# A change to a kernel

A Trainium2 kernel in raw Bass. Each change is traced through the code before it is run; then its result is given, and at the end why.

## The inputs

From the reference program:

~~~python
kernel_name = 'mk_adj_preln_d2_adj_r2_79a6ce'
~~~

The reference program's inputs, by name, type and shape:

~~~text
x: float32 [4096, 128]
adj: float32 [4096, 4096]
L0_gnn_W0: float32 [128, 128]
L0_gnn_b0: float32 [128]
L0_gnn_W1: float32 [128, 128]
L0_gnn_b1: float32 [128]
L1_gnn_W: float32 [128, 128]
L1_gnn_b: float32 [128]
~~~

## The kernel

This version passes the check below. Parts that the changes do not touch are left out, as marked.

~~~python
from contextlib import ExitStack
import concourse.bass as bass
from concourse import mybir
ALU = mybir.AluOpType
ACT = mybir.ActivationFunctionType
AX_X = mybir.AxisListType.X
F32 = mybir.dt.float32
F32R = mybir.dt.float32r
U8 = mybir.dt.uint8
U16 = mybir.dt.uint16
I32 = mybir.dt.int32
P = 128
# ... lines 13 to 15 left out
def build(nc, x, adj, W0, b0, W1, b1, Wg, bg, out):
    N, E = x.shape
    assert E == P
    BW = 512
    NB = N // BW
    NJ = N // P
    RT = BW // P
    UNITS = NJ // 2
# ... lines 24 to 28 left out
    SLOTS = 4
    W = E + 1
    assert LOADS == NB * UNITS and NC * RT == UNITS
    x_rows = x.rearrange("(m p a) d -> p m (a d)", p=P, a=2)
    out_rows = out.rearrange("(m p a) d -> p m (a d)", p=P, a=2)
# ... lines 34 to 37 left out
    with ExitStack() as ctx:
# ... lines 39 to 41 left out
        def place(name, shape, dt, offset=None):
            n = SIZE[dt]
            for s in shape[1:]:
                n *= s
            n = -(-n // 32) * 32
            if offset is None:
                offset = at["next"]
                at["next"] += n
            return nc.alloc_sbuf_tensor_at(name, list(shape), dt, offset=offset), offset, offset + n
        adjT, adjT_at, _ = place("adjT", [P, NB, UNITS, BW], U16)
        high, high_at, _ = place("high", [P, N], F32R)
        low, low_at, _ = place("low", [P, N], F32R)
        feat, feat_at, _ = place("feat", [P, NJ, W], F32)
        prob, prob_at, _ = place("prob", [P, 2, 2, BW], F32)
        mixed, mixed_at, _ = place("mixed", [P, RT, W], F32)
        ident, _, _ = place("ident", [P, P], F32)
        ones, _, _ = place("ones", [P, P], F32)
        WgT, _, _ = place("WgT", [P, P], F32)
        tiny_row, _, _ = place("tiny_row", [P, W], F32)
        deg_part, _, _ = place("deg_part", [P, NJ, NC], F32)
        attends, _, _ = place("attends", [P, NJ], F32)
        keeps, _, _ = place("keeps", [P, NJ], F32)
        deg, _, _ = place("deg", [P, NJ], F32)
        dinv, _, _ = place("dinv", [P, NJ], F32)
        norm, _, _ = place("norm", [P, NJ], F32)
        minus_half, _, _ = place("minus_half", [P, NJ], F32)
        rec, _, _ = place("rec", [P, RT], F32)
        share, _, _ = place("share", [P, RT], F32)
        stats, _, _ = place("stats", [P, RT, 6], F32)
        mean_var, _, _ = place("mean_var", [P, RT, 2], F32)
        var_eps, _, _ = place("var_eps", [P, RT], F32)
        rstd, _, _ = place("rstd", [P, RT], F32)
        row_scale, _, _ = place("row_scale", [P, RT], F32)
        row_shift, _, _ = place("row_shift", [P, RT], F32)
        largest, _, _ = place("largest", [P, 1], F32)
        top, _, _ = place("top", [1, 1], F32)
        all_safe, _, _ = place("all_safe", [1, 1], I32)
        own_at = at["next"]
        chunk, _, o = place("chunk", [P, CHUNKS, CC], F32, offset=own_at)
        nat, _, o = place("nat", [P, NATS, CC], U8, offset=o)
        lowT, lowT_at, o = place("lowT", [P, BW], F32R, offset=o)
        square, _, _ = place("square", [P, RT, P], F32, offset=lowT_at)
        W1T_high, _, o = place("W1T_high", [P, P], F32R, offset=o)
        W1T_low, _, o = place("W1T_low", [P, P], F32R, offset=o)
        bias1, _, o = place("bias1", [P, P], F32, offset=o)
        assert o <= nc.sbuf_usable_end, o - nc.sbuf_usable_end
        highT, _, _ = place("highT", [P, BW], F32R, offset=mixed_at)
        z, z_at, o = place("z", [P, NJ, P], F32, offset=own_at)
        x_block, x_block_at, o = place("x_block", [P, RT, P], F32, offset=o)
        assert o <= nc.sbuf_usable_end, o - nc.sbuf_usable_end
        scan = prob[:, 0, :, :]
        row_max, max_all = prob[:, 1, 0, :], prob[:, 1, 1, :]
        feat_total = mixed
# ... lines 95 to 101 stand in the diff
        blk = UNITS * BW * 2
        x_in, _, _ = place("x_in", [P, NJ, P], F32, offset=adjT_at + 7 * blk)
        h_in, _, _ = place("h_in", [P, NJ, P], F32, offset=adjT_at + 6 * blk)
        o = adjT_at + 5 * blk
        w_in, _, o = place("w_in", [P, 3, P], F32, offset=o)
        W0T_high, _, o = place("W0T_high", [P, P], F32R, offset=o)
        W0T_low, _, o = place("W0T_low", [P, P], F32R, offset=o)
        bias0, _, o = place("bias0", [P, P], F32, offset=o)
        x_stats, _, o = place("x_stats", [P, NJ, 6], F32, offset=o)
        x_mv, _, o = place("x_mv", [P, NJ, 2], F32, offset=o)
        x_var, _, o = place("x_var", [P, NJ], F32, offset=o)
        x_std, _, o = place("x_std", [P, NJ], F32, offset=o)
        x_rstd, _, o = place("x_rstd", [P, NJ], F32, offset=o)
        col0, _, o = place("col0", [P, NJ], F32, offset=o)
        col0_set, _, o = place("col0_set", [P, NJ], F32, offset=o)
        col0_sum, _, o = place("col0_sum", [P, 1], F32, offset=o)
        node, _, o = place("node", [P, NJ], I32, offset=o)
        nf_rows, _, o = place("nf_rows", [P, 1], F32, offset=o)
        node_f, _, o = place("node_f", [P, NJ], F32, offset=o)
# ... lines 121 to 123 left out
        pS = bank("pS", [P, 2, 2, BW])
        pAcc = bank("pAcc", [P, 2, BW])
        pTurn = bank("pTurn", [P, BW])
        pMisc = bank("pMisc", [P, BW])
        def sem(name):
            return ctx.enter_context(nc.semaphore(name))
        def each(name, count):
            return [sem(f"{name}{k}") for k in range(count)]
        x_loaded, w_loaded, bias_loaded, col0_loaded = each("x_loaded", 4), sem("w_loaded"), sem("bias_loaded"), sem("col0_loaded")
        zeroed, consts_ready, node_ready = sem("zeroed"), sem("consts_ready"), sem("node_ready")
        x_stats_made, x_means_made, x_var_ready = sem("x_stats_made"), sem("x_means_made"), sem("x_var_ready")
        x_std_ready, x_rstd_ready, h_ready = sem("x_std_ready"), sem("x_rstd_ready"), sem("h_ready")
        w_turned, w_high_ready, w_low_ready = sem("w_turned"), sem("w_high_ready"), sem("w_low_ready")
        h_turned, high_ready, low_ready = sem("h_turned"), sem("high_ready"), sem("low_ready")
        col0_step, col0_counted, col0_total, nf_ready, rows_ready = (sem("col0_step"), sem("col0_counted"), sem("col0_total"),
                                                                     sem("nf_ready"), sem("rows_ready"))
        feat_made, feat_ready, feat_totalled = each("feat_made", 2), each("feat_ready", 2), each("feat_totalled", 2)
        tiny_made, tiny_ready, feat_ones = each("tiny_made", 2), each("tiny_ready", 2), sem("feat_ones")
        chunk_loaded, cast_done, mask_landed = each("chunk_loaded", CHUNKS), sem("cast_done"), each("mask_landed", RT)
        scores_ready, exp_ready, prob_ready, prob_used = (each("scores_ready", 2), each("exp_ready", 2),
# ... lines 144 to 150 stand in the diff
                                                                  sem("max_spread"), sem("shifted"))
        x_block_loaded, x1_made, x1_stored = sem("x_block_loaded"), sem("x1_made"), sem("x1_stored")
        x1_stats, x1_means, x1_var, x1_rstd = sem("x1_stats"), sem("x1_means"), sem("x1_var"), sem("x1_rstd")
        scale_ready, shift_ready, z_ready = sem("scale_ready"), sem("shift_ready"), sem("z_ready")
        self_loops = sem("self_loops")
        x1_loaded, bg_loaded, x1_biased = sem("x1_loaded"), sem("bg_loaded"), sem("x1_biased")
        z_high_ready, z_low_ready = sem("z_high_ready"), sem("z_low_ready")
        wide_by_dve, wide_by_act, adj_used = sem("wide_by_dve"), sem("wide_by_act"), sem("adj_used")
        agg_kept, res_made, res_ready, res_stored = sem("agg_kept"), sem("res_made"), sem("res_ready"), each("res_stored", 2)
        LN = 4
# ... lines 161 to 167 stand in the diff
        def load_of(k):
            b, c, tt = k // UNITS, k % UNITS // RT, k % RT
            return b, c, tt
# ... lines 171 to 186 stand in the diff
            with eng.If(safe == 1):
                plain()
            with eng.Else():
# ... lines 190 to 194 left out
        def _(sp):
            def load_adj(k):
                b, c, tt = load_of(k)
                t = RT * b + tt
                wait(sp, cast_done, k - CHUNKS + 1)
                sp.dma_start(chunk[:, k % CHUNKS, :], adj_rows[t // 2, t % 2, :, c * CC:(c + 1) * CC])\
                    .then_inc(chunk_loaded[k % CHUNKS], 16)
            def turn_adj(k):
                b, c, tt = load_of(k)
                sp.wait_ge(cast_done, k + 1)
                if k == 5 * UNITS:
                    sp.wait_ge(rows_ready, 1)
                    sp.wait_ge(feat_ready[0], GROUPS)
                sp.dma_start_transpose(adjT[:, b, RT * c:RT * (c + 1), tt * P:(tt + 1) * P], nat[:, k % NATS, :].bitcast(U16))\
                    .then_inc(mask_landed[tt], 16)
            def store_h1(b):
                cols = slice(b * BW, (b + 1) * BW)
                sp.wait_ge(h1_high, b + 1)
                sp.dma_start(hiT_dram[:, cols], highT[:, :].bitcast(F32)).then_inc(h1_stored, 16)
                sp.wait_ge(h1_low, b + 1)
                sp.dma_start(loT_dram[:, cols], lowT[:, :].bitcast(F32)).then_inc(h1_stored, 16)
            for k in range(CHUNKS):
                load_adj(k)
            for k in range(LOADS):
                turn_adj(k)
                if k + CHUNKS < LOADS:
                    load_adj(k + CHUNKS)
# ... lines 222 to 231 stand in the diff
                if b == 0:
                    sp.wait_ge(feat_ready[1], GROUPS)
                    sp.wait_ge(cast_done, LOADS)
                wait(sp, x1_stored, 16 * b)
                wait(sp, z_ready, b)
                sp.dma_start(x_block[:, :, :].rearrange("p (m a) d -> p m (a d)", a=2), x_rows[:, 2 * b:2 * b + 2, :])\
                    .then_inc(x_block_loaded, 16)
            def store_x1(b):
                sp.wait_ge(x1_made, b + 1)
                sp.dma_start(x1_dram[:, RT * b:RT * (b + 1), :], x_block[:, :, :]).then_inc(x1_stored, 16)
            for b in range(NB):
                load_x(b)
                store_x1(b)
            sp.wait_ge(x1_stored, 16 * NB)
            sp.wait_ge(prob_used[1], NB * UNITS)
# ... lines 247 to 258 stand in the diff
            nc.gpsimd.memset(ones[:, :], 1.0).then_inc(consts_ready, 1)
            pool.wait_ge(zeroed, 1)
            nc.gpsimd.affine_select(out=ident[:, :], in_=ident[:, :], compare_op=ALU.not_equal, fill=1.0, base=0,
# ... lines 262 to 268 left out
            def total_feat(L):
                pool.wait_ge(feat_ready[L], GROUPS)
                if L == 1:
                    pool.wait_ge(epi_step[0], NB * EPI[0])
                    pool.wait_ge(h1_turned, NB)
                for grp in range(1, GROUPS):
                    wait(pool, feat_totalled[L], grp - 1)
# ... lines 276 to 278 left out
            def root_x1(b):
                pool.wait_ge(x1_var, b + 1)
                wait(pool, shift_ready, b)
# ... lines 282 to 293 left out
            nc.gpsimd.tensor_tensor(dinv[:, :], deg[:, :], minus_half[:, :], ALU.pow).then_inc(dinv_ready, 1)
# ... lines 295 to 304 left out
        def _(act):
# ... lines 306 to 310 left out
            for row, b in ((bias0, b0), (bias1, b1)):
                act.dma_start(row[:, :], b.rearrange("(a d) -> a d", a=1).broadcast_to([P, P])).then_inc(bias_loaded, 16)
            def cast_adj(k):
                b, c, tt = load_of(k)
# ... lines 315 to 320 left out
            def x_root(k):
                act.wait_ge(x_var_ready, k + 1)
                tiles = slice(LT * k, LT * (k + 1))
                nc.scalar.activation(x_std[:, tiles], x_var[:, tiles], ACT.Sqrt).then_inc(x_std_ready, 1)
            def high_of_x(grp):
                act.wait_ge(h_turned, grp + 1)
                nc.scalar.activation(high[:, grp * BW:(grp + 1) * BW], group_bank(grp), ACT.Relu).then_inc(high_ready, 1)
# ... lines 328 to 330 left out
            nc.scalar.activation(W0T_high[:, :], pMisc[:, 0:P], ACT.Copy).then_inc(w_high_ready, 1)
            nc.scalar.activation(W1T_high[:, :], pMisc[:, P:2 * P], ACT.Copy).then_inc(w_high_ready, 1)
            nc.scalar.activation(WgT[:, :], pMisc[:, 2 * P:3 * P], ACT.Copy).then_inc(w_high_ready, 1)
# ... lines 334 to 349 left out
            def keep_acc(L, b):
                act.wait_ge(prob_used[L], (b + 1) * UNITS)
                if L == 0:
                    wait(act, h1_stored, 32 * b)
                    wait(act, h1_low, b)
                else:
                    wait(act, x1_made, b)
                if b == 0:
                    act.wait_ge(tiny_ready[L], 1)
                nc.scalar.activation(mixed[:, :, :].rearrange("p (k t) d -> p k (t d)", k=2), pAcc[:, :, 0:2 * W],
                                     ACT.Copy).then_inc(acc_kept[L], 1)
            def high_of_h1(b):
                act.wait_ge(h1_turned, b + 1)
                act.wait_ge(epi_step[0], b * EPI[0] + 6)
                if b == NB - 1:
# ... lines 365 to 375 stand in the diff
                        if u == 0 and b > 0:
                            keep_acc(L, b - 1)
                        if L == 0 and g + LEAD < LOADS:
# ... lines 379 to 384 stand in the diff
            high_of_h1(NB - 1)
            def guarded():
                for b in range(NB):
                    for u in range(UNITS):
                        act.wait_ge(shifted, b * UNITS + u + 1)
# ... lines 390 to 423 stand in the diff
                tiles = range(LT * k, LT * (k + 1))
                dve.wait_ge(x_loaded[k], 16)
                for t in tiles:
                    last = nc.vector.bn_stats(x_stats[:, t, :], x_in[:, t, :])
                last.then_inc(x_stats_made, 1)
                dve.wait_ge(x_stats_made, k + 1)
                for t in tiles:
                    last = nc.vector.bn_aggr(x_mv[:, t, :], x_stats[:, t, :])
                last.then_inc(x_means_made, 1)
                dve.wait_ge(x_means_made, k + 1)
                sl = slice(tiles[0], tiles[-1] + 1)
                nc.vector.tensor_scalar(x_var[:, sl], x_mv[:, sl, 1], EPS_LN, None, ALU.add).then_inc(x_var_ready, 1)
            def x_normal(k):
                tiles = range(LT * k, LT * (k + 1))
                sl = slice(tiles[0], tiles[-1] + 1)
# ... lines 439 to 441 left out
                for t in tiles:
                    last = nc.vector.tensor_scalar(h_in[:, t, :], x_in[:, t, :], x_mv[:, t, 0:1], x_rstd[:, t:t + 1],
                                                   ALU.subtract, ALU.mult)
                last.then_inc(h_ready, 1)
            def low_of_x(grp):
                cols = slice(grp * BW, (grp + 1) * BW)
                dve.wait_ge(high_ready, grp + 1)
                nc.vector.scalar_tensor_tensor(out=low[:, cols], in0=group_bank(grp), scalar=0.0,
                                               in1=high[:, cols].bitcast(F32), op0=ALU.max,
                                               op1=ALU.subtract).then_inc(low_ready, 1)
            def keep_feat(L, grp):
                dve.wait_ge(feat_made[L], grp + 1)
                row = bias0 if L == 0 else bias1
                nc.vector.tensor_tensor(feat[:, RT * grp:RT * (grp + 1), 0:E],
                                        feat_bank(L, grp).rearrange("p (t d) -> p t d", t=RT),
                                        row[:, :].rearrange("p (a d) -> p a d", a=1).broadcast_to([P, RT, P]),
                                        ALU.add).then_inc(feat_ready[L], 1)
# ... lines 459 to 488 left out
            nc.vector.tensor_reduce(col0_sum[:, :], col0_set[:, :], AX_X, ALU.add).then_inc(col0_counted, 1)
# ... lines 490 to 494 left out
            nc.vector.tensor_copy(nf_rows[:, :], pMisc[:, 3 * P:3 * P + 1]).then_inc(nf_ready, 1)
# ... lines 496 to 503 left out
            def epilogue(L, b, step):
                s = epi_step[L]
                done = b * EPI[L]
                tiles = slice(RT * b, RT * (b + 1))
                rows = mixed[:, :, 0:E]
                if step == 0:
                    dve.wait_ge(acc_kept[L], b + 1)
                    dve.wait_ge(tiny_ready[L], 1)
                    dve.wait_ge(rows_ready, 1)
                    nc.vector.tensor_tensor(mixed[:, :, :], mixed[:, :, :],
                                            tiny_row[:, :].rearrange("p (a d) -> p a d", a=1).broadcast_to([P, RT, W]),
                                            ALU.add).then_inc(s, 1)
                elif step == 1:
                    dve.wait_ge(s, done + 1)
                    nc.vector.reciprocal(rec[:, :], mixed[:, :, E]).then_inc(s, 1)
                elif step == 2:
                    dve.wait_ge(s, done + 2)
                    nc.vector.tensor_tensor(share[:, :], rec[:, :], attends[:, tiles], ALU.mult).then_inc(s, 1)
                elif step == 3:
                    dve.wait_ge(s, done + 3)
                    for t in range(RT):
                        last = nc.vector.scalar_tensor_tensor(out=mixed[:, t, 0:E], in0=mixed[:, t, 0:E],
                                                              scalar=share[:, t:t + 1], in1=feat[:, RT * b + t, 0:E],
                                                              op0=ALU.mult, op1=ALU.add)
                    last.then_inc(s, 1)
                elif step == 4:
                    dve.wait_ge(s, done + 4)
                    nc.vector.scalar_tensor_tensor(
                        out=rows, in0=rows, scalar=0.0,
                        in1=keeps[:, tiles].rearrange("p (t a) -> p t a", a=1).broadcast_to([P, RT, E]),
                        op0=ALU.max, op1=ALU.mult).then_inc(s, 1)
            def norms(b, step):
# ... lines 536 to 540 left out
                else:
                    dve.wait_ge(epi_step[0], b * EPI[0] + 6)
                    nc.vector.tensor_reduce(norm[:, RT * b:RT * (b + 1)], square[:, :, :], AX_X, ALU.add)\
                        .then_inc(epi_step[0], 1)
            def low_of_h1(b):
                dve.wait_ge(h1_high, b + 1)
                cols = slice(b * BW, (b + 1) * BW)
                part_high, part_low = (highT[:, :], lowT[:, :]) if b < NB - 1 else (high[:, cols], low[:, cols])
                nc.vector.tensor_tensor(part_low, pTurn[:, :], part_high.bitcast(F32), ALU.subtract).then_inc(h1_low, 1)
            def residual(b):
                dve.wait_ge(epi_step[1], b * EPI[1] + 5)
                dve.wait_ge(x_block_loaded, 16 * (b + 1))
                nc.vector.tensor_tensor(x_block[:, :, :], x_block[:, :, :], mixed[:, :, 0:E], ALU.add).then_inc(x1_made, 1)
            def statistics(b):
                dve.wait_ge(x1_made, b + 1)
                for t in range(RT):
                    last = nc.vector.bn_stats(stats[:, t, :], x_block[:, t, :])
                last.then_inc(x1_stats, 1)
            def means(b):
                dve.wait_ge(x1_stats, b + 1)
                for t in range(RT):
                    last = nc.vector.bn_aggr(mean_var[:, t, :], stats[:, t, :])
                last.then_inc(x1_means, 1)
# ... lines 564 to 575 left out
            def normal(b):
                dve.wait_ge(shift_ready, b + 1)
                for t in range(RT):
                    last = nc.vector.tensor_scalar(z[:, RT * b + t, :], x_block[:, t, :], row_scale[:, t:t + 1],
                                                   row_shift[:, t:t + 1], ALU.mult, ALU.add)
                last.then_inc(z_ready, 1)
            def add_self_loops(b):
                for t in range(RT):
                    diag = adj_tile(b, RT * b + t)[:, t * P:(t + 1) * P]
                    last = nc.vector.tensor_tensor(diag, diag, ident[:, :], ALU.add)
                last.then_inc(self_loops, 1)
            def first_epilogue_at(b, u):
# ... lines 588 to 597 left out
                elif u == 7:
                    low_of_h1(b)
            def second_epilogue_at(b, u):
                if u == 1:
                    for step in range(3):
                        epilogue(1, b, step)
                elif u == 2:
                    epilogue(1, b, 3)
                elif u == 3:
                    epilogue(1, b, 4)
                    residual(b)
                elif u == 4:
                    statistics(b)
                    add_self_loops(b)
                elif u == 5:
                    means(b)
                    variances(b)
                elif u == 10:
                    scales(b)
# ... lines 617 to 622 stand in the diff
                        g = b * UNITS + u
                        if L == 0 and u % RT == 0:
                            for tt in range(RT):
                                dve.wait_ge(mask_landed[tt], 16 * (g // RT + 1))
                        pr = prob[:, u % 2, :, :]
                        dve.wait_ge(exp_ready[L], g + 1)
                        nc.vector.tensor_tensor(pr, pr, adj_unit(b, u), ALU.mult).then_inc(prob_ready[L], 1)
                        if b == 0 and u == 10:
# ... lines 631 to 657 stand in the diff
            nc.vector.tensor_scalar(deg[:, :], deg[:, :], 1.0, None, ALU.add).then_inc(deg_ready, 1)
            def guarded():
                tiny(1)
                for b in range(NB):
                    for u in range(UNITS):
                        g = b * UNITS + u
                        dve.wait_ge(scan_scores, g + 1)
                        if u == 0:
                            wait(dve, prob_used[1], b * UNITS)
                        wait(dve, row_max_step, 2 * g)
                        nc.vector.tensor_tensor(scan, pS[:, u % 2, :, :], adj_unit(b, u), ALU.mult).then_inc(masked, 1)
                        dve.wait_ge(masked, g + 1)
                        if u == 0:
                            wait(dve, max_spread, b)
# ... lines 672 to 677 left out
                    for u in range(UNITS):
                        g = b * UNITS + u
                        dve.wait_ge(scores_ready[1], g + 1)
                        wait(dve, prob_used[1], g)
                        for h in range(2):
                            last = nc.vector.tensor_tensor(scan[:, h, :], pS[:, u % 2, h, :], max_all, ALU.subtract)
                        last.then_inc(shifted, 1)
                        dve.wait_ge(exp_ready[1], g + 1)
                        nc.vector.scalar_tensor_tensor(out=scan, in0=scan, scalar=3e38, in1=adj_unit(b, u),
                                                       op0=ALU.min, op1=ALU.mult).then_inc(prob_ready[1], 1)
# ... lines 688 to 746 stand in the diff
                nc.tensor.matmul(dst, a_high, b_high, start=True, stop=False)
                nc.tensor.matmul(dst, a_high, b_low, start=False, stop=False)
                return nc.tensor.matmul(dst, a_low, b_high, start=False, stop=True)
            def turn_h(grp):
                pe.wait_ge(h_ready, grp // 2 + 1)
                wait(pe, low_ready, grp - 3)
                for t in range(4):
                    mm = nc.tensor.transpose(group_bank(grp)[:, t * P:(t + 1) * P], h_in[:, 4 * grp + t, :], ident[:, :])
                mm.then_inc(h_turned, 1)
            def make_feat(L, grp):
                if L == 0:
                    pe.wait_ge(low_ready, grp + 1)
                elif grp < NB - 1:
# ... lines 760 to 766 stand in the diff
                    mm = product3(feat_bank(L, grp)[:, t * P:(t + 1) * P], high[:, cols], low[:, cols],
                                  WT_high[:, :], WT_low[:, :])
                mm.then_inc(feat_made[L], 1)
            def sum_feat(L):
                pe.wait_ge(feat_totalled[L], GROUPS - 1)
                for t in range(RT):
                    mm = nc.tensor.matmul(pMisc[:, 0:W], ones[:, :], feat_total[:, t, :], start=(t == 0), stop=(t == RT - 1))
                mm.then_inc(tiny_made[L], 1)
            pe.wait_ge(consts_ready, 3)
            pe.wait_ge(w_loaded, 48)
            for k in range(3):
                nc.tensor.transpose(pMisc[:, k * P:(k + 1) * P], w_in[:, k, :], ident[:, :]).then_inc(w_turned, 1)
# ... lines 779 to 781 left out
            make_feat(0, 0)
            make_feat(0, 1)
            turn_h(4)
            turn_h(5)
            make_feat(0, 2)
            make_feat(0, 3)
            turn_h(6)
            turn_h(7)
            for grp in range(4, GROUPS):
                make_feat(0, grp)
            pe.wait_ge(col0_counted, 1)
            nc.tensor.matmul(pMisc[:, 3 * P:3 * P + 1], ones[:, :], col0_sum[:, :], start=True, stop=True)\
                .then_inc(col0_total, 1)
            pe.wait_ge(low_ready, GROUPS)
            pe.wait_ge(feat_ready[0], GROUPS)
            def unit_scores(b, u):
                rows = slice(b * BW, (b + 1) * BW)
                for h in range(2):
# ... lines 800 to 808 stand in the diff
                    wait(pe, acc_kept[L], b)
                for h in range(2):
                    first, last = u == 0 and h == 0, u == UNITS - 1 and h == 1
                    for t in range(RT):
                        mm = nc.tensor.matmul(pAcc[:, t // 2, (t % 2) * W:(t % 2 + 1) * W],
                                              prob[:, buf, h, t * P:(t + 1) * P], feat[:, 2 * u + h, :],
                                              start=(first and t % 2 == 0), stop=(last and t % 2 == 1),
                                              skip_group_check=True)
                mm.then_inc(prob_used[L], 1)
# ... lines 818 to 832 stand in the diff
                        if L == 0 and b > 0 and u == 5:
                            turn_h1(b - 1)
                        mix(L, b, u, u % 2)
            def guarded():
                sum_feat(1)
                for b in range(NB):
                    for u in range(UNITS):
                        g = b * UNITS + u
                        if u < 2:
                            wait(pe, shifted, b * UNITS)
                        else:
                            pe.wait_ge(masked, g - 1)
                        unit_scores(b, u).then_inc(scan_scores, 1)
                    pe.wait_ge(max_spread, b + 1)
                    for u in range(UNITS):
                        if u >= 2:
                            pe.wait_ge(shifted, b * UNITS + u - 1)
# ... lines 850 to 890 stand in the diff
    import numpy as _np
    import concourse.bacc as _bacc
    from concourse import mybir as _mybir
# ... lines 894 to 900 left out
    for i, (shape, dtype) in enumerate(_OUTS):
# ... lines 902 to 906 left out
~~~

## The check

Each version is built for the chip and then run in the instruction-level simulator with its race detector on. The run must end, and the outputs must be finite and agree with the reference within bounds. A version can fail by a data race, a semaphore race, a deadlock, NaN or inf, wrong values, a read of memory that it has not written, or a refusal by the build. The simulator fills memory that was never written with NaN and refuses most reads of bytes that still belong to an earlier tile. The race detector takes semaphore waits and drains, with what follows from them, as order. Queue order serves between TensorE's matmuls and transposes, except in the row-tile case below; on another engine it does not order a compute instruction's write after an earlier compute instruction's read, whatever the distance. It also counts as data races, when nothing orders them, two engines on one PSUM bank and 32-partition quadrant, reads included; two matmuls from different row tiles of one tiling mode into one bank and quadrant; and two Pool instructions in which different Q7 cores both read or both write the same 16 partitions, the cores being counted from each operand's start partition. A wait on an engine's compute instruction covers its earlier compute instructions. Most reads of SBUF or PSUM bytes last written under another tensor's name are refused, padding included.

## Change 1, to the kernel above

~~~diff
--- before.py
+++ after.py
@@ -95,7 +95,7 @@
         z_high, _, _ = place("z_high", [P, NJ, P], F32R, offset=high_at)
         z_low, _, _ = place("z_low", [P, NJ, P], F32R, offset=low_at)
         x1, _, _ = place("x1", [P, NJ, P], F32, offset=feat_at)
-        adj_wide, _, _ = place("adj_wide", [P, SLOTS, BW], F32R, offset=prob_at)
+        adj_wide, _, _ = place("adj_wide", [P, SLOTS, BW], F32R, offset=z_at + 2 * RT * P * 4)
         res, _, _ = place("res", [P, 2, RT, P], F32, offset=z_at)
         bg_all, _, _ = place("bg_all", [P, P], F32, offset=x_block_at)
         aggT, _, _ = place("aggT", [P, BW], F32, offset=mixed_at)
@@ -144,7 +144,7 @@
                                                           each("prob_ready", 2), each("prob_used", 2))
         acc_kept, epi_step = each("acc_kept", 2), each("epi_step", 2)
         h1_turned, h1_high, h1_low, h1_stored = sem("h1_turned"), sem("h1_high"), sem("h1_low"), sem("h1_stored")
-        h1_loaded = each("h1_loaded", NB)
+        h1_loaded, early_scores = each("h1_loaded", NB), sem("early_scores")
         norm_top, norm_turned, norm_row, range_known = sem("norm_top"), sem("norm_turned"), sem("norm_row"), sem("range_known")
         deg_summed, deg_ready, dinv_ready = sem("deg_summed"), sem("deg_ready"), sem("dinv_ready")
         scan_scores, masked, row_max_step, max_spread, shifted = (sem("scan_scores"), sem("masked"), sem("row_max_step"),
@@ -161,7 +161,8 @@
         LT = NJ // LN
         GROUPS = NJ // RT
         EPI = (7, 5)
-        PROJECT, FINISH = 7, 12
+        KEEP, PROJECT, FINISH = 11, 16, 22
+        PROJECT_FIRST, FINISH_FIRST = 4, 9
         def wait(eng, s, value):
             if value > 0:
                 eng.wait_ge(s, value)
@@ -171,16 +172,26 @@
         def group_bank(grp):
             return pS[:, (grp // 2) % 2, grp % 2, :]
         def feat_bank(L, grp):
-            return pAcc[:, grp % 2, :] if L == 0 else group_bank(grp)
+            return pAcc[:, grp % 2, :] if L == 0 else (pMisc[:, :], pTurn[:, :], pMisc[:, :], pAcc[:, 0, :])[grp] if grp < 4 else pAcc[:, 1 - grp % 2, :]
         def adj_unit(b, u):
             return adjT[:, b, u, :].bitcast(U8).rearrange("p (i a) -> p a i", a=2)
         def adj_tile(b, t):
             return adj_unit(b, t // 2)[:, t % 2, :]
-        def wide_on_act(b, t):
-            return t % 4 == 3 if b == 0 else t % 2 == 1
-        def wide_before(b, t):
-            by_act = sum(wide_on_act(bb, tt) for bb in range(b + 1) for tt in range(NJ if bb < b else t))
-            return by_act, b * NJ + t - by_act
+        LATE = NJ - RT
+        AGG = [(b, t) for b in range(2) for t in range(LATE)] + [(b, t) for b in range(2) for t in range(LATE, NJ)]
+        AGG += [(b, t) for b in range(2, NB) for t in range(NJ)]
+        AGG_AT = {bt: k for k, bt in enumerate(AGG)}
+        def wide_on_act(k):
+            return k % 3 != 2 if k < LATE else k % 2 == 1
+        def wide_before(k):
+            by_act = sum(wide_on_act(kk) for kk in range(k))
+            return by_act, k - by_act
+        def split_at(u):
+            return u // 2 - 1 if u % 2 == 1 and u >= 3 else None
+        def agg_bank(b):
+            return pS[:, 0, b % 2, :]
+        def agg_done(b):
+            return AGG_AT[b, NJ - 1] + 1
         def second_attention(eng, plain, guarded):
             eng.wait_ge(range_known, 1)
             safe = eng.value_load(all_safe[0:1, 0:1], min_val=0, max_val=1)
@@ -222,10 +233,10 @@
                 at_unit = k - LEAD
                 if at_unit >= UNITS and at_unit % UNITS == 9:
                     store_h1(at_unit // UNITS - 1)
-            sp.wait_ge(scores_ready[0], NB * UNITS)
-            sp.wait_ge(h1_stored, 32 * (NB - 1))
             for b in range(NB - 1):
                 cols = slice(b * BW, (b + 1) * BW)
+                sp.wait_ge(scores_ready[0], (NB - 1) * UNITS + (RT // 2) * (b + 1))
+                sp.wait_ge(h1_stored, 32 * (NB - 1))
                 sp.dma_start(high[:, cols].bitcast(F32), hiT_dram[:, cols]).then_inc(h1_loaded[b], 16)
                 sp.dma_start(low[:, cols].bitcast(F32), loT_dram[:, cols]).then_inc(h1_loaded[b], 16)
             def load_x(b):
@@ -247,12 +258,17 @@
             sp.dma_start(x1[:, :, :], x1_dram[:, :, :]).then_inc(x1_loaded, 16)
             sp.wait_ge(z_ready, NB)
             sp.dma_start(bg_all[:, :], bg.rearrange("(a d) -> a d", a=1).broadcast_to([P, P])).then_inc(bg_loaded, 16)
-            for b in range(NB):
+            for b in range(NB - 1):
                 sp.wait_ge(res_ready, b + 1)
                 sp.dma_start(out_rows[:, 2 * b:2 * b + 2, :],
                              res[:, b % 2, :, :].rearrange("p (m a) d -> p m (a d)", a=2)).then_inc(res_stored[b % 2], 16)
-            for k in range(2):
-                sp.wait_ge(res_stored[k], 16 * (NB // 2))
+            b = NB - 1
+            for m in range(2):
+                sp.wait_ge(res_ready, NB + m)
+                sp.dma_start(out_rows[:, 2 * b + m, :],
+                             res[:, b % 2, 2 * m:2 * m + 2, :].rearrange("p a d -> p (a d)")).then_inc(res_stored[b % 2], 16)
+            sp.wait_ge(res_stored[0], 16 * (NB // 2))
+            sp.wait_ge(res_stored[1], 16 * (NB // 2 + 1))
         @block.gpsimd
         def _(pool):
             nc.gpsimd.memset(ident[:, :], 0.0).then_inc(zeroed, 1)
@@ -365,11 +381,19 @@
                     act.wait_ge(scores_ready[0], NB * UNITS)
                 dst = highT[:, :] if b < NB - 1 else high[:, b * BW:(b + 1) * BW]
                 nc.scalar.activation(dst, pTurn[:, :], ACT.Copy).then_inc(h1_high, 1)
+            def high_of_z(grp):
+                act.wait_ge(z_ready, grp + 1)
+                act.wait_ge(scores_ready[1], (NB - 1) * UNITS + min((RT // 2) * (grp + 1), UNITS))
+                tiles = slice(RT * grp, RT * (grp + 1))
+                nc.scalar.activation(z_high[:, tiles, :], z[:, tiles, :], ACT.Relu).then_inc(z_high_ready, 1)
             def attention(L):
                 for b in range(NB):
                     for u in range(UNITS):
                         g = b * UNITS + u
-                        act.wait_ge(scores_ready[L], g + 1)
+                        if L == 1 and g < 2:
+                            act.wait_ge(early_scores, g + 1)
+                        else:
+                            act.wait_ge(scores_ready[L], g + 1)
                         wait(act, prob_used[L], g - 1)
                         nc.scalar.activation(prob[:, u % 2, :, :], pS[:, u % 2, :, :], ACT.Exp,
                                              scale=SCALE).then_inc(exp_ready[L], 1)
@@ -379,6 +403,8 @@
                             cast_adj(g + LEAD)
                         if L == 0 and b > 0 and u == 6:
                             high_of_h1(b - 1)
+                        if L == 1 and b == NB - 1 and split_at(u) is not None:
+                            high_of_z(split_at(u))
             act.wait_ge(bias_loaded, 32)
             attention(0)
             keep_acc(0, NB - 1)
@@ -390,34 +416,38 @@
                         nc.scalar.activation(scan, scan, ACT.Exp, scale=SCALE).then_inc(exp_ready[1], 1)
                     if b < NB - 1:
                         keep_acc(1, b)
+                for grp in range(GROUPS - 1):
+                    high_of_z(grp)
             second_attention(act, lambda: attention(1), guarded)
-            keep_acc(1, NB - 1)
-            def high_of_z(grp):
-                act.wait_ge(z_ready, grp + 1)
-                tiles = slice(RT * grp, RT * (grp + 1))
-                nc.scalar.activation(z_high[:, tiles, :], z[:, tiles, :], ACT.Relu).then_inc(z_high_ready, 1)
-            def widen(b, t):
+            def widen(k):
+                b, t = AGG[k]
                 if t // RT == b:
                     act.wait_ge(self_loops, b + 1)
-                wait(act, adj_used, b * NJ + t - SLOTS + 1)
-                nc.scalar.activation(adj_wide[:, t % SLOTS, :], adj_tile(b, t), ACT.Copy).then_inc(wide_by_act, 1)
-            def keep_agg(b):
-                act.wait_ge(adj_used, (b + 1) * NJ)
+                if k < SLOTS:
+                    act.wait_ge(z_low_ready, GROUPS - 2)
+                wait(act, adj_used, k - SLOTS + 1)
+                nc.scalar.activation(adj_wide[:, k % SLOTS, :], adj_tile(b, t), ACT.Copy).then_inc(wide_by_act, 1)
+            def keep_agg(b, half=None):
+                act.wait_ge(adj_used, agg_done(b))
                 wait(act, res_made, b)
-                nc.scalar.activation(aggT[:, :], pAcc[:, b % 2, :], ACT.Copy).then_inc(agg_kept, 1)
-            act.wait_ge(scores_ready[1], NB * UNITS)
-            act.wait_ge(prob_used[1], NB * UNITS)
-            for grp in range(2):
-                high_of_z(grp)
-            for b in range(NB):
-                for t in range(NJ):
-                    if wide_on_act(b, t):
-                        widen(b, t)
-                    if b == 0 and t % RT == 0 and t // RT + 2 < GROUPS:
-                        high_of_z(t // RT + 2)
-                    if b > 0 and t == 1:
-                        keep_agg(b - 1)
-            keep_agg(NB - 1)
+                cols = slice(0, BW) if half is None else slice(half * BW // 2, (half + 1) * BW // 2)
+                nc.scalar.activation(aggT[:, cols], agg_bank(b)[:, cols], ACT.Copy).then_inc(agg_kept, 1)
+            for k in range(2):
+                if wide_on_act(k):
+                    widen(k)
+            keep_acc(1, NB - 1)
+            for k in range(2, NB * NJ):
+                b, t = AGG[k]
+                if wide_on_act(k):
+                    widen(k)
+                if (b, t) == (1, 8):
+                    high_of_z(GROUPS - 1)
+                if b == 2 and t == 1:
+                    keep_agg(0)
+                if b > 1 and t == KEEP:
+                    keep_agg(b - 1)
+            keep_agg(NB - 1, 0)
+            keep_agg(NB - 1, 1)
         @block.vector
         def _(dve):
             def x_variances(k):
@@ -617,6 +647,12 @@
                     shifts(b)
                 elif u == 11:
                     normal(b)
+            def low_of_z(grp):
+                dve.wait_ge(z_high_ready, grp + 1)
+                tiles = slice(RT * grp, RT * (grp + 1))
+                nc.vector.scalar_tensor_tensor(out=z_low[:, tiles, :], in0=z[:, tiles, :], scalar=0.0,
+                                               in1=z_high[:, tiles, :].bitcast(F32), op0=ALU.max,
+                                               op1=ALU.subtract).then_inc(z_low_ready, 1)
             def attention(L):
                 for b in range(NB):
                     for u in range(UNITS):
@@ -631,27 +667,30 @@
                             tiny(L)
                         if b > 0:
                             (first_epilogue_at if L == 0 else second_epilogue_at)(b - 1, u)
+                        if L == 1 and b == NB - 1 and split_at(u) is not None:
+                            low_of_z(split_at(u))
             attention(0)
             dve.wait_ge(prob_used[0], NB * UNITS)
             last = NB - 1
+            for step in range(4):
+                epilogue(0, last, step)
             keep_feat(1, 0)
-            for step in range(3):
-                epilogue(0, last, step)
-            epilogue(0, last, 3)
             epilogue(0, last, 4)
-            keep_feat(1, 1)
             norms(last, 0)
             norms(last, 1)
+            keep_feat(1, 1)
+            dve.wait_ge(epi_step[0], NB * EPI[0])
+            nc.vector.tensor_reduce(largest[:, :], norm[:, :], AX_X, ALU.max).then_inc(norm_top, 1)
             keep_feat(1, 2)
             low_of_h1(last)
-            dve.wait_ge(epi_step[0], NB * EPI[0])
-            nc.vector.tensor_reduce(largest[:, :], norm[:, :], AX_X, ALU.max).then_inc(norm_top, 1)
-            for grp in range(3, GROUPS):
+            for grp in range(3, 6):
                 keep_feat(1, grp)
             dve.wait_ge(norm_turned, 1)
             nc.vector.tensor_reduce(top[:, :], pMisc[0:1, P:2 * P], AX_X, ALU.max).then_inc(norm_row, 1)
             dve.wait_ge(norm_row, 1)
             nc.vector.tensor_scalar(all_safe[:, :], top[:, :], SAFE_SCORE / SCALE, None, ALU.is_le).then_inc(range_known, 1)
+            keep_feat(1, 6)
+            keep_feat(1, 7)
             dve.wait_ge(cast_done, LOADS)
             nc.vector.tensor_reduce(deg[:, :], deg_part[:, :, :], AX_X, ALU.add).then_inc(deg_summed, 1)
             dve.wait_ge(deg_summed, 1)
@@ -688,59 +727,59 @@
                     if b < NB - 1:
                         for u in range(UNITS):
                             second_epilogue_at(b, u)
+                for grp in range(GROUPS - 1):
+                    low_of_z(grp)
             second_attention(dve, lambda: attention(1), guarded)
-            def low_of_z(grp):
-                dve.wait_ge(z_high_ready, grp + 1)
-                tiles = slice(RT * grp, RT * (grp + 1))
-                nc.vector.scalar_tensor_tensor(out=z_low[:, tiles, :], in0=z[:, tiles, :], scalar=0.0,
-                                               in1=z_high[:, tiles, :].bitcast(F32), op0=ALU.max,
-                                               op1=ALU.subtract).then_inc(z_low_ready, 1)
-            def widen(b, t):
+            def widen(k):
+                b, t = AGG[k]
                 if t // RT == b:
                     dve.wait_ge(self_loops, b + 1)
-                wait(dve, adj_used, b * NJ + t - SLOTS + 1)
-                nc.vector.tensor_copy(adj_wide[:, t % SLOTS, :], adj_tile(b, t)).then_inc(wide_by_dve, 1)
-            def finish(b):
-                dve.wait_ge(res_made, b + 1)
+                if k < SLOTS:
+                    dve.wait_ge(z_low_ready, GROUPS - 2)
+                    dve.wait_ge(z_high_ready, GROUPS - 2)
+                wait(dve, adj_used, k - SLOTS + 1)
+                nc.vector.tensor_copy(adj_wide[:, k % SLOTS, :], adj_tile(b, t)).then_inc(wide_by_dve, 1)
+            def finish(b, tiles=range(RT)):
+                dve.wait_ge(res_made, b + 1 + (b == NB - 1 and tiles[0] > 0))
                 dve.wait_ge(x1_biased, NB)
                 wait(dve, res_stored[b % 2], 16 * (b // 2))
-                for t in range(RT):
+                for t in tiles:
                     row = b * RT + t
                     last = nc.vector.scalar_tensor_tensor(
                         out=res[:, b % 2, t, :], in0=pMisc[:, t * P:(t + 1) * P], scalar=dinv[:, row:row + 1],
                         in1=x1[:, row, :], op0=ALU.mult, op1=ALU.add)
                 last.then_inc(res_ready, 1)
-            dve.wait_ge(prob_used[1], NB * UNITS)
-            for t in range(SLOTS - 1):
-                widen(0, t)
-            for step in range(5):
-                epilogue(1, last, step)
-                if step in (0, 3):
-                    low_of_z(step // 3)
-            residual(last)
-            add_self_loops(last)
-            for t in range(NJ):
-                if t >= SLOTS - 1 and not wide_on_act(0, t):
-                    widen(0, t)
-                if t % RT == 1 and 2 <= t // RT + 2 < GROUPS - 1:
-                    low_of_z(t // RT + 2)
-                if t == 4:
+            for k in range(NB * NJ):
+                b, t = AGG[k]
+                if not wide_on_act(k):
+                    widen(k)
+                if k == 2:
+                    for step in range(3):
+                        epilogue(1, last, step)
+                elif k == 5:
+                    epilogue(1, last, 3)
+                elif k == 8:
+                    epilogue(1, last, 4)
+                    residual(last)
+                elif k == 11:
                     statistics(last)
+                elif k == 14:
                     means(last)
                     variances(last)
-                if t == 14:
+                elif k == 17:
+                    add_self_loops(last)
+                elif k == 23:
                     scales(last)
                     shifts(last)
                     normal(last)
-                if t == 22:
+                elif (b, t) == (1, 10):
                     low_of_z(GROUPS - 1)
-            for b in range(1, NB):
-                for t in range(NJ):
-                    if not wide_on_act(b, t):
-                        widen(b, t)
-                    if t == FINISH:
-                        finish(b - 1)
-            finish(NB - 1)
+                if b == 2 and t == FINISH_FIRST:
+                    finish(0)
+                if b > 1 and t == FINISH:
+                    finish(b - 1)
+            finish(NB - 1, range(0, RT // 2))
+            finish(NB - 1, range(RT // 2, RT))
         @block.tensor
         def _(pe):
             def product3(dst, a_high, a_low, b_high, b_low):
@@ -760,7 +799,12 @@
                     pe.wait_ge(h1_loaded[grp], 32)
                 else:
                     pe.wait_ge(h1_low, NB)
-                wait(pe, feat_ready[L], grp - (2 if L == 0 else 4) + 1)
+                if L == 0:
+                    wait(pe, feat_ready[0], grp - 1)
+                else:
+                    if grp == 3:
+                        pe.wait_ge(acc_kept[0], NB)
+                    wait(pe, feat_ready[1], grp - 1)
                 WT_high, WT_low = (W0T_high, W0T_low) if L == 0 else (W1T_high, W1T_low)
                 for t in range(4):
                     cols = slice((RT * grp + t) * P, (RT * grp + t + 1) * P)
@@ -800,9 +844,12 @@
                     cols = slice((2 * u + h) * P, (2 * u + h + 1) * P)
                     mm = product3(pS[:, u % 2, h, :], high[:, cols], low[:, cols], high[:, rows], low[:, rows])
                 return mm
+            def first_scores(g):
+                pe.wait_ge(h1_loaded[0], 32)
+                unit_scores(0, g).then_inc(early_scores, 1)
             def scores(L, g):
                 wait(pe, exp_ready[L], g - 1)
-                unit_scores(g // UNITS, g % UNITS).then_inc(scores_ready[L], 1)
+                unit_scores(g // UNITS, g % UNITS).then_inc(scores_ready[L], 3 if L == 1 and g == 2 else 1)
             def mix(L, b, u, buf):
                 pe.wait_ge(prob_ready[L], b * UNITS + u + 1)
                 if u == 0:
@@ -818,15 +865,18 @@
             def turn_h1(b):
                 pe.wait_ge(epi_step[0], b * EPI[0] + 5)
                 wait(pe, h1_low, b)
+                if b == NB - 1:
+                    pe.wait_ge(feat_ready[1], 2)
                 for t in range(RT):
                     mm = nc.tensor.transpose(pTurn[:, t * P:(t + 1) * P], mixed[:, t, 0:E], ident[:, :])
                 mm.then_inc(h1_turned, 1)
             def attention(L):
-                scores(L, 0)
+                if L == 0:
+                    scores(L, 0)
                 for b in range(NB):
                     for u in range(UNITS):
                         g = b * UNITS + u
-                        if g + 1 < NB * UNITS:
+                        if g + 1 < NB * UNITS and (L == 0 or g > 0):
                             scores(L, g + 1)
                         if b == 0 and u == 8:
                             sum_feat(L)
@@ -850,41 +900,50 @@
                         unit_scores(b, u).then_inc(scores_ready[1], 1)
                         mix(1, b, u, 0)
             attention(0)
+            make_feat(1, 0)
+            make_feat(1, 1)
             pe.wait_ge(exp_ready[0], NB * UNITS)
-            for grp in range(3):
-                make_feat(1, grp)
+            first_scores(0)
+            make_feat(1, 2)
+            make_feat(1, 3)
             turn_h1(NB - 1)
-            for grp in range(3, GROUPS):
-                make_feat(1, grp)
+            make_feat(1, 4)
+            make_feat(1, 5)
+            first_scores(1)
             pe.wait_ge(norm_top, 1)
+            pe.wait_ge(feat_ready[1], 3)
             nc.tensor.transpose(pMisc[0:1, P:2 * P], largest[:, :], ident[:, :]).then_inc(norm_turned, 1)
+            make_feat(1, 6)
+            make_feat(1, 7)
             pe.wait_ge(feat_ready[1], GROUPS)
             second_attention(pe, lambda: attention(1), guarded)
-            def project(b):
-                pe.wait_ge(agg_kept, b + 1)
+            def project(b, tiles=range(RT)):
+                pe.wait_ge(agg_kept, b + 1 + (b == NB - 1 and tiles[0] > 0))
                 wait(pe, res_ready, b)
-                for t in range(RT):
+                for t in tiles:
                     mm = nc.tensor.matmul(pMisc[:, t * P:(t + 1) * P], aggT[:, t * P:(t + 1) * P], WgT[:, :],
                                           start=True, stop=True)
                 mm.then_inc(res_made, 1)
-            pe.wait_ge(acc_kept[1], NB)
-            for b in range(NB):
-                for t in range(NJ):
-                    by_act, by_dve = wide_before(b, t)
-                    if wide_on_act(b, t):
-                        pe.wait_ge(wide_by_act, by_act + 1)
-                    else:
-                        pe.wait_ge(wide_by_dve, by_dve + 1)
-                    if b == 0 and t % RT == 0:
-                        pe.wait_ge(z_low_ready, t // RT + 1)
-                    if t == 0:
-                        wait(pe, agg_kept, b - 1)
-                    nc.tensor.matmul(pAcc[:, b % 2, :], z_high[:, t, :], adj_wide[:, t % SLOTS, :], start=(t == 0), stop=False)
-                    nc.tensor.matmul(pAcc[:, b % 2, :], z_low[:, t, :], adj_wide[:, t % SLOTS, :], start=False,
-                                     stop=(t == NJ - 1)).then_inc(adj_used, 1)
-                    if t == PROJECT and b > 0:
-                        project(b - 1)
-            project(NB - 1)
+            pe.wait_ge(exp_ready[1], NB * UNITS)
+            for k, (b, t) in enumerate(AGG):
+                by_act, by_dve = wide_before(k)
+                if wide_on_act(k):
+                    pe.wait_ge(wide_by_act, by_act + 1)
+                else:
+                    pe.wait_ge(wide_by_dve, by_dve + 1)
+                if b == 0 and t % RT == 0:
+                    pe.wait_ge(z_low_ready, t // RT + 1)
+                if t == 0:
+                    wait(pe, agg_kept, b - 1)
+                nc.tensor.matmul(agg_bank(b), z_high[:, t, :], adj_wide[:, k % SLOTS, :], start=(t == 0), stop=False)
+                nc.tensor.matmul(agg_bank(b), z_low[:, t, :], adj_wide[:, k % SLOTS, :], start=False,
+                                 stop=(t == NJ - 1)).then_inc(adj_used, 1)
+                if b == 2 and t == PROJECT_FIRST:
+                    project(0)
+                if b > 1 and t == PROJECT:
+                    project(b - 1)
+            project(NB - 1, range(0, RT // 2))
+            project(NB - 1, range(RT // 2, RT))
 _INS = ['x', 'adj', 'L0_gnn_W0', 'L0_gnn_b0', 'L0_gnn_W1', 'L0_gnn_b1', 'L1_gnn_W', 'L1_gnn_b']
 _OUTS = [((4096, 128), 'float32')]
 def kernel(**inputs):
~~~

### Trace

1. Hunks. N=4096, NB=8, NJ=32, UNITS=16, RT=4, GROUPS=8, LATE=28, EPI=(7,5).
- `adj_wide` (8192 B) moves from `prob_at` to `z_at+4096`, over z tiles 8..23; `res` holds z tiles 0..7.
- New `early_scores`; KEEP 11, PROJECT 16, FINISH 22, FIRST 4 and 9.
- `feat_bank(1,g)` for g=0..7: pMisc, pTurn, pMisc, pAcc0, pAcc1, pAcc0, pAcc1, pAcc0. New AGG order; `agg_bank(b)` is `pS[:,0,b%2]`.
- SP: per-block waits before the reload of high/low; last store split.
- ACT, DVE: z split moves into attention(1); widen reordered; last keep and finish halved.
- PE: `first_scores`, +3 at g=2, `make_feat` waits, aggregation by AGG.

2. SP reload. Block b waits `scores_ready[0] >= 114+2b`, that is units u≤2b+1 of block 7, which read column tiles up to 4b+3. Later units read later columns and rows of block 7. Closed by that wait.

3. `make_feat(1,0)` writes all of pMisc. It waits only `h1_loaded[0]`. Earlier DVE readers of pMisc (`nf_rows`, `tiny(0)` at b=0, u=10) precede the DVE increments of `prob_ready[0]` that PE waited on, which cover them. `make_feat(1,1)` writes pTurn; the last readers, `high_of_h1(6)` (ACT, u=6) and `low_of_h1(6)` (DVE, u=7), are covered by later `exp_ready[0]` and `prob_ready[0]` waits in block 7.

4. Bank reuse. Group g waits `feat_ready[1] >= g-1`, so keep_feat of g-2 is done.
- g2 (pMisc) after keep 0.
- g3 (pAcc0) after `acc_kept[0] >= 8`; g4 (pAcc1) follows in the same queue, after the same wait.
- g5, g6, g7 after keeps 3, 4, 5, the previous users of the same banks.
- `turn_h1(7)` waits `feat_ready[1] >= 2`, freeing pTurn.
- The transpose into `pMisc[0:1, P:2P]` waits `feat_ready[1] >= 3`.
- `sum_feat(1)` against the `top` read: covered by `range_known`.

Does `keep_feat(1,0)` overwrite feat too early? It rewrites tiles 0..3 after `prob_used[0] >= 128`. `keep_feat(1,7)` rewrites tiles 28..31, read by `epilogue(0,7,3)`; DVE waited `epi_step[0] >= 56`. All hold.

5. Cycle in the hand-over? DVE: epilogue 0..3, keep 0, step 4, norms, keep 1, largest, keep 2, `low_of_h1(7)`, keeps 3..5, `top`. PE: f0, f1, first_scores(0), f2 (keep 0), f3 (keep 1), turn_h1 (step 39+1=54, keep 1; the count is 7·7+5=54), f4 (keep 2), f5 (keep 3, after `low_of_h1(7)`, which needs only turn_h1 and ACT's copy), transpose, f6 (keep 4), f7 (`h1_low >= 8`, keep 5). Every need is issued earlier. `norms(last,0)` is left out. No cycle appears.

6. Early scores. Units (0,0) and (0,1) read columns 0..511 and rows of block 0, covered by `h1_loaded[0] >= 32`; pS is free after `exp_ready[0] >= 128`. `scores_ready[1]` is 3 after g=2, then g+1, ending at 128. ACT's waits `>= g+1` for g≥2 land on exact values. PE skips scores at g=0 and issues `scores(1,2)` at g=1 after `exp_ready[1] >= 1`. Exp now writes `prob` at g=0 gated only by `early_scores`; PE's last reads of prob are covered by ACT's `prob_used[0] >= 128` in `keep_acc(0,7)`. In the guarded branch the early scores are overwritten by PE in queue order and never read.

7. z split inside block 7. `split_at`: u=3,5,...,15 give groups 0..6. `high_of_z(g)` waits `scores_ready[1] >= 112+2(g+1)`, covering high/low columns of group g; rows of block 7 (group 7) are split only later, with `min(16,16)`, value 128. `z_ready >= g+1`: group 6 needs `normal(6)` at DVE u=11, asked at u=15; group 4 needs only block 5's work. `low_of_z` inherits the scores order through `z_high_ready`. Closed.

8. `adj_wide` over z tiles 8..23 (groups 2..5). Is z still read there? ACT's first widen waits `z_low_ready >= 6`: groups 0..5 read by DVE, each after `z_high_ready`, hence after ACT's read. Slots: k=0,1,3 on ACT, k=2 on DVE, all with that wait. Group 6 (tiles 24..27) and group 7 lie outside. Later `normal(7)` writes tiles 28..31 only. `res` over tiles 0..7 is written after waits descending from those reads. Closed.

9. Aggregation banks. PE waits `exp_ready[1] >= 128`, so ACT is off pS. pAcc stays free for `keep_acc(1,7)`. Blocks 0 and 1 accumulate in separate banks, so each `start=True` clears only its own bank, as the Trainium skill, PSUM — Partial Sum Buffer, states for zero regions. AGG: k0..27 block 0, k28..55 block 1, k56..59 and k60..63 the late tiles; `agg_done(0)`=60, `agg_done(1)`=64. PE at (0,28), k56, waits `z_low_ready >= 8`: `normal(7)` at DVE k23, `high_of_z(7)` at ACT k36, `low_of_z(7)` at DVE k38, which needs `adj_used >= 35` only. Satisfied.

10. Block 2 starts at k64 on bank 0 and waits `agg_kept >= 1`. ACT at k65 runs `widen(65)` (odd, `adj_used >= 62`, reachable), then `keep_agg(0)` (`adj_used >= 60`). Reachable. During that read of bank 0, PE may write bank 1 only.

11. aggT aliases `mixed`. `keep_agg(0)` must follow `residual(7)` at DVE k8. `adj_used >= 60` follows PE's wait on DVE's widen k11, which covers it. Self loops of block 7 come at k17; widen of (7,28..31) waits `self_loops >= 8`; on DVE (k252, k254) that is a wait on its own earlier increment.

12. Project and finish chain. project(0) at k68; finish(0) at k73; `keep_agg(1)` at k75 waits `res_made >= 1`; project(1) at k80 waits `agg_kept >= 2`, `res_ready >= 1`; finish(1) at k86. Block 3 start waits `agg_kept >= 2`. Pattern repeats with `keep_agg(b-1)` at t=11. `x1_biased` increments are left out; `x1_loaded` depends on `x1_stored` from `residual(7)`, early enough.

13. Tail. `keep_agg(7,0)` gives `agg_kept`=8, `keep_agg(7,1)` gives 9. `project(7, tiles 0,1)` waits 8 and `res_ready >= 7`, writes `pMisc[:,0:256]`, `res_made`=8. `finish(7, tiles 0,1)` waits `res_made >= 8` and DVE reads `pMisc[:,0:256]` on all partitions. `project(7, tiles 2,3)` waits `agg_kept >= 9` and `wait(pe, res_ready, b)` with b=7, already met, then writes `pMisc[:,256:512]`. Is this write ordered against that read? pMisc is 512 fp32, one bank. `res_ready` reaches 8 only with the first finish, and PE never waits for 8; `agg_kept`=9 comes from ACT, independent of DVE's finish. DVE's first finish waits only on the first project. The Trainium skill, PSUM — Partial Sum Buffer, states that disjoint columns in one bank and quadrant still collide. Nothing orders the two: a PSUM bank conflict.

14. Final stores: `res_stored[1]` gets b=1,3,5 plus two halves, 80 = 16·5; `res_stored[0]` 64. The two halves share a semaphore, but SP waits only for the full 80. Counts agree.

15. Weighing. No deadlock or bad count was found before the tail. The unordered pair in step 13 exists on every schedule and in both branches, and the check counts two engines on one bank and quadrant as a data race. The forecast is a data race on pMisc between the second half of `project(7)` and the first half of `finish(7)`.

Verdict before the run: it fails with a data race (chance of passing: 5 in 100).

### Result

The version failed with a data race.

~~~text
PsumBankConflict: PSUM bank conflict (core 0): DVE READ(pMisc) and the earlier PE WRITE(pMisc) both use PSUM bank 7, partitions 0-31, and nothing orders them: the earlier instruction is PE instruction #4397 and engine DVE is only synchronized with PE instructions through #4395.
Prior Instruction I-14756 :  PE Matmult out=[dt.float32@pMisc_set+384:[[512, 128], [1, 128]]] in=[dt.float32@WgT_57_set:[[128, 128], [1, 128]], dt.float32@aggT_93_set+384:[[512, 128], [1, 128]]] start_tensor_calc=True stop_tensor_calc=True tile_size=(128, 128) tile_position=(0, 0)  update:S[res_made]++1
Current Instruction I-6510 : DVE TensorScalarPtr wait:S[res_stored1]>=48 out=[dt.float32@res_91_set+512:[[1024, 128], [1, 128]]] in=[dt.float32@pMisc_set:[[512, 128], [1, 128]], dt.float32@dinv_63_set+28:[[32, 128], [1, 1]], dt.float32@x1_89_set+3584:[[4096, 128], [1, 128]]] op0=AluOpType.mult reverse0=False op1=AluOpType.add reverse1=False apply_transpose=False is_tensor_scalar_addr=False is_scalar_tensor_tensor=True is_tensor_tensor_scan=False negate_second_output=False 
~~~

## Trying a fix

Step 13 found it. I-14756, PE #4397, is tile 3 of `project(7)`; I-6510 is `finish(7)` reading tile 0, and DVE is synchronized only through #4395, tile 1. The second project must wait for `res_ready` 8; moving it to another bank would need that bank proved free.

~~~diff
--- before.py
+++ after.py
@@ -920,5 +920,5 @@
             def project(b, tiles=range(RT)):
                 pe.wait_ge(agg_kept, b + 1 + (b == NB - 1 and tiles[0] > 0))
-                wait(pe, res_ready, b)
+                wait(pe, res_ready, b + (b == NB - 1 and tiles[0] > 0))
                 for t in tiles:
                     mm = nc.tensor.matmul(pMisc[:, t * P:(t + 1) * P], aggT[:, t * P:(t + 1) * P], WgT[:, :],
~~~

The second project now waits for `res_ready` 8, which the first finish raises after needing only `res_made` 8 from the first project, so no cycle forms. Its own finish waits for `res_made` 9. `keep_agg(7, 1)` stays independent. The late stores raise `res_stored[1]` past 48 only after the first finish waited for 48, so that count is safe. A second fault hidden in the last two stores is the small remaining risk. Chance of passing: 93 in 100.

The patched version passed the check.

The patched version passed, so the added order ends the reported conflict in the simulator; it was not run on a chip. It cures the fault and keeps the halved tail, but gives up the overlap of the second project with the first finish. "must wait" is too strong, as another bank would also do. The first finish waits for `x1_biased` and `res_stored[1]` too, not for `res_made` alone.

## Why change 1 failed

The rule is in the Trainium skill, PSUM — Partial Sum Buffer: two engines that use one bank and quadrant at the same time collide even on disjoint columns. Before the change one `project(b)` wrote all four tiles before its single `res_made` increment, which `finish(b)` waited on, and the next `project` waited on `res_ready`. On a chip (not run), an overlap in time would raise `PSUM_COLLISION`, status 1004, and could corrupt DVE's reads, by the same page.

The trace in hindsight. Step 13 decided it and named the reported pair.

Three slips did not affect the outcome. Step 5 writes "39+1=54"; that sum is 40, and the wait is 7·7+5=54, as the step then states. Step 6 says Exp at g=0 is "gated only by `early_scores`"; `second_attention` also makes ACT wait `range_known >= 1` first. Step 13 says DVE's first finish "waits only on the first project"; `finish` also waits `x1_biased` and `res_stored[1]`, but neither orders it against the second `project` half.

Step 3 (`tiny` reading pMisc), step 5 (`norms(last, 0)`) and step 12 (`x1_biased`) rested on left-out lines. The patched version alters only one wait in `project`, so those doubts are settled for the check on the branch that it ran. The trace named no second fault.

To carry over. When a matmul-then-evacuate stage is split into halves so that they overlap, check whether both halves lie in one PSUM bank and share a 32-partition quadrant. If they do, disjoint columns are not enough: the second write needs another bank, other quadrants, or an order, either way round, against the first half's read.
